# Two-layer transformer: attention gated by ternary and routed-expert FFN outputs

A Trainium2 kernel in raw Bass, and a series of changes to it. Each change is traced through the code, then its result is given.

Each attention stage walks 64 chunks, one per head and block of 512 queries, in 8 steps of two 128-key tiles. Tensor builds the score tiles in `st`, the look-ahead score blocks in `jb` for the row maxima two chunks ahead, the value products in `ov` and the probability sums in `su`. The row maximum enters the scores through row `DH` of `qb` against a row of `-MAXROW` in `kb`. Scalar applies `Exp` into the four `prob` slots that lie in `k.xn` and `k.xnT`, Vector and Pool form the remainders, and `copy_out` saves `ov` and `su` for `project` in the next chunk. Counting semaphores such as `st_ready`, `exp_done`, `pv_done`, `ov_saved` and `proj_ready` order the engines.

## The inputs

The reference program's inputs, by name, type and shape:

~~~text
L0_attn_x: float32 [1, 2048, 128]
L0_attn_kernel: float32 [3, 16, 128, 64]
L0_attn_WO: float32 [1, 1024, 128]
L0_ffn_W1: float32 [512, 128]
L0_ffn_b1: float32 [512]
L0_ffn_W2: float32 [128, 512]
L0_ffn_b2: float32 [128]
L1_attn_qkv_w: float32 [3072, 128]
L1_attn_out_w: float32 [128, 1024]
L1_attn_bias_p: float32 [16, 1, 1]
L1_attn_bias_a: float32 [16, 1, 1]
L1_attn_rope_freqs: float32 [32]
L1_ffn_Wr: float32 [128, 8]
L1_ffn_br: float32 [8]
L1_ffn_ln_g: float32 [128]
L1_ffn_ln_b: float32 [128]
L1_ffn_W1: float32 [8, 128, 512]
L1_ffn_b1: float32 [8, 512]
L1_ffn_W2: float32 [8, 512, 128]
L1_ffn_b2: float32 [8, 128]
~~~

## The kernel

This version passes the check below. Parts that the changes do not touch are left out, as marked.

~~~python
import concourse.bass as bass
from concourse import mybir
from contextlib import ExitStack
F32 = mybir.dt.float32
F16 = mybir.dt.float16
BF16 = mybir.dt.bfloat16
ALU = mybir.AluOpType
ACT = mybir.ActivationFunctionType
AX = mybir.AxisListType
P = 128
D = 128
S = 2048
H = 16
DH = 64
NT = S // P
QC = 512
NC = S // QC
NCH = H * NC
KP = 2
NS = NT // KP
FF = 512
FT = FF // P
NE = 8
LN_EPS = 1e-05
TINY = 1e-30
MAXROW = P
RING = 4
LAG = 3
ROUND = 12582912.0
LINE = 2 * S
BW = S - P + S - QC + QC
AHEAD = 2
NJ = 16
ROW_STEP, OUT_STEPS = 1, (4, 5)
POOL_STEPS = ((0, 1, 5), tuple(range(NS)))
WINS, WIN_LEAD = 4, 2
LOADS = 6
class Memory:
    def __init__(self, nc, ctx):
        self.nc, self.ctx = nc, ctx
    def sb(self, name, shape, dt=F32):
        return self.ctx.enter_context(self.nc.sbuf_tensor(name, shape, dt))
    def ps(self, name, shape, dt=F32):
        return self.ctx.enter_context(self.nc.psum_tensor(name, shape, dt))
    def sem(self, name):
        return self.ctx.enter_context(self.nc.semaphore(name))
def is_zero(n):
    return isinstance(n, int) and n == 0
def apart(eng, sem):
    eng.wait_ge(sem, 1)
def flat(ap):
    return ap.rearrange("p a b -> p (a b)")
def constants_stage(nc, k, x):
    with ExitStack() as ctx:
        m = Memory(nc, ctx)
        zeroed, made, loaded = m.sem("c_zeroed"), m.sem("c_made"), m.sem("c_loaded")
        block = ctx.enter_context(nc.Block())
        @block.sync
        def _(sp):
            sp.dma_start(k.x[:, :, :], x.rearrange("a (t p) m -> p (a t) m", p=P)).then_inc(loaded, 16)
            sp.wait_ge(loaded, 16)
        @block.gpsimd
        def _(pool):
            nc.gpsimd.memset(k.ident[:, :], 0.0).then_inc(zeroed, 1)
            nc.gpsimd.memset(k.ones[:, :], 1.0)
            nc.gpsimd.memset(k.ones32[:, :], 1.0 / 32)
            pool.wait_ge(zeroed, 1)
            nc.gpsimd.affine_select(out=k.ident[:, :], in_=k.ident[:, :], compare_op=ALU.not_equal, fill=1.0,
                                    base=0, pattern=[[-1, P]], channel_multiplier=1)
def layernorm_stage(nc, k, tag, src, dst, dstT, affine=None):
    with ExitStack() as ctx:
        m = Memory(nc, ctx)
        stats, mv = m.sb(tag + "stats", [P, NT, 6]), m.sb(tag + "mv", [P, NT, 2])
        std, rstd = m.sb(tag + "std", [P, NT]), m.sb(tag + "rstd", [P, NT])
        tp = m.ps(tag + "tp", [P, 4, 4, P])
        stats_done, mv_done, var_done = m.sem(tag + "stats_done"), m.sem(tag + "mv_done"), m.sem(tag + "var_done")
        std_done, rstd_done, tile_done = m.sem(tag + "std_done"), m.sem(tag + "rstd_done"), m.sem(tag + "tile_done")
        turned, copied, scaled = m.sem(tag + "turned"), m.sem(tag + "copied"), m.sem(tag + "scaled")
        block = ctx.enter_context(nc.Block())
        @block.vector
        def _(ve):
            for t in range(NT):
                nc.vector.bn_stats(stats[:, t, :], src[:, t, :]).then_inc(stats_done, 1)
            for t in range(NT):
                ve.wait_ge(stats_done, t + 1)
                nc.vector.bn_aggr(mv[:, t, :], stats[:, t, :]).then_inc(mv_done, 1)
            ve.wait_ge(mv_done, NT)
            nc.vector.tensor_scalar(std[:, :], mv[:, :, 1], LN_EPS, None, ALU.add).then_inc(var_done, 1)
            ve.wait_ge(std_done, 1)
            nc.vector.reciprocal(rstd[:, :], std[:, :]).then_inc(rstd_done, 1)
            ve.wait_ge(rstd_done, 1)
            for t in range(NT):
# ... lines 93 to 96 left out
                else:
                    gain, shift = affine
                    ins.then_inc(scaled, 1)
                    ve.wait_ge(scaled, 2 * t + 1)
                    nc.vector.tensor_tensor(dst[:, t, :], dst[:, t, :], gain, ALU.mult).then_inc(scaled, 1)
                    ve.wait_ge(scaled, 2 * t + 2)
                    nc.vector.tensor_tensor(dst[:, t, :], dst[:, t, :], shift, ALU.add).then_inc(tile_done, 1)
        @block.tensor
        def _(pe):
            for t in range(NT):
                pe.wait_ge(tile_done, t + 1)
                nc.tensor.transpose(tp[:, t // 4, t % 4, :], dst[:, t, :], k.ident[:, :]).then_inc(turned, 1)
        @block.scalar
        def _(act):
            act.wait_ge(var_done, 1)
            nc.scalar.activation(std[:, :], std[:, :], ACT.Sqrt).then_inc(std_done, 1)
            for g in range(4):
                act.wait_ge(turned, 4 * g + 4)
                nc.scalar.activation(dstT[:, 4 * g * P:4 * (g + 1) * P], flat(tp[:, g, :, :]), ACT.Copy)\
                   .then_inc(copied, 1)
def ternary_ffn_stage(nc, k, W1, b1, W2, b2, gate):
    with ExitStack() as ctx:
# ... lines 119 to 133 left out
        def _(sp):
            sp.dma_start(w[:, 0, :].rearrange("p (j m) -> p j m", m=D),
                         W1.rearrange("(j p) m -> p j m", p=P)).then_inc(loaded, 16)
            sp.dma_start(w[:, 1, :], W2).then_inc(loaded, 16)
            sp.dma_start(bias1[:, :], b1.rearrange("(j p) -> p j", p=P),
                         allow_slow_non_contiguous=True).then_inc(loaded, 16)
            sp.dma_start(bias2[:, :], b2.rearrange("(a d) -> a d", a=1)).then_inc(loaded, 16)
        @block.scalar
        def _(act):
            act.wait_ge(loaded, 64)
            for i in range(2):
                nc.scalar.activation(mag[:, i, :], w[:, i, :], ACT.Abs).then_inc(mags, 1)
            for i in range(2):
                act.wait_ge(turned, i + 1)
                nc.scalar.activation(wT[:, i, :], ps[:, 1 + i, :], ACT.Copy).then_inc(copied, 1)
            for j in range(FT):
                for c in range(NC):
                    n = NC * j + c
                    act.wait_ge(up, n + 1)
                    nc.scalar.activation(hT[:, j, c * QC:(c + 1) * QC], ps[:, n % 4, :], ACT.Gelu,
                                         bias=bias1[:, j:j + 1]).then_inc(act_done, 1)
            for g in range(NT // 4):
                act.wait_ge(down, g + 1)
                nc.scalar.activation(flat(gate[:, 4 * g:4 * g + 4, :]), ps[:, 4 + g, :], ACT.Silu).then_inc(gated, 1)
# ... lines 158 to 179 left out
        def _(pe):
            pe.wait_ge(chain, 2)
            nc.tensor.matmul(ps[:, 0, 0:2], k.ones[:, 0:P], part[:, :], start=True, stop=True).then_inc(summed, 1)
            for i in range(2):
                pe.wait_ge(scaled, i + 1)
                for j in range(FT):
                    last = nc.tensor.transpose(ps[:, 1 + i, j * P:(j + 1) * P], t[:, i, j * P:(j + 1) * P],
                                               k.ident[:, :])
                last.then_inc(turned, 1)
            pe.wait_ge(copied, 2)
            for j in range(FT):
# ... lines 191 to 197 left out
            for q in range(NT):
# ... lines 199 to 203 left out
                if q % 4 == 3:
                    last.then_inc(down, 1)
def peak_of_weights(nc, ve, link, w, n, hi, lo, amax):
    for i in range(n):
# ... lines 208 to 215 left out
        def _(sp):
            for i in range(3):
                sp.dma_start(w[:, i, :].rearrange("p (h d) -> p h d", h=H),
                             W[i].rearrange("h m d -> m h d")).then_inc(loaded, 16)
            for half in range(2):
                sp.dma_start(k.wo[half * DH:(half + 1) * DH, :, :],
                             Wo[0].rearrange("(d h) m -> d h m", h=H)).then_inc(loaded, 16)
            sp.wait_ge(loaded, 80)
def turn_weights_stage(nc, k, w, Wqkv, Wo):
    with ExitStack() as ctx:
        m = Memory(nc, ctx)
        NW = 3 * H * DH // P
# ... lines 228 to 231 left out
        NG = (NW + H) // 4
        block = ctx.enter_context(nc.Block())
        @block.sync
        def _(sp):
            sp.dma_start(raw[:, :, :], Wqkv.rearrange("(t p) m -> p t m", p=P)).then_inc(loaded, 16)
            for half in range(2):
                sp.dma_start(out2[:, :, half, :], Wo.rearrange("m (h d) -> m h d", h=H)).then_inc(loaded_o, 16)
        @block.tensor
        def _(pe):
            pe.wait_ge(loaded, 16)
            for g in range(NG):
                if g == NW // 4:
                    pe.wait_ge(loaded_o, 32)
                if g >= 8:
                    pe.wait_ge(copied, g - 7)
                for q in range(4):
                    t = 4 * g + q
                    src = raw[:, t, :] if t < NW else out2[:, t - NW, :, :].rearrange("p a d -> p (a d)")
                    last = nc.tensor.transpose(ps[:, g % 8, q, :], src, k.ident[:, :])
                last.then_inc(turned, 1)
        @block.scalar
        def _(act):
            for g in range(NG):
                act.wait_ge(turned, g + 1)
                n = 4 * g
                if n < NW:
                    i, at = n // 8, (n % 8) * P
                    dst = w[:, i, at:at + 4 * P]
                else:
                    dst = flat(k.wo[:, n - NW:n - NW + 4, :])
                nc.scalar.activation(dst, flat(ps[:, g % 8, :, :]), ACT.Copy).then_inc(copied, 1)
TWO_PI_PARTS = (6.28125, 2029.0 / 2**20, 2 * 3.141592653589793 - 6.28125 - 2029.0 / 2**20)
HALF_PI = 1.5707963267948966
PI_INSIDE = 3.1415925
# ... lines 266 to 275 left out
        def _(sp):
            for q in range(P // 32):
                sp.dma_start(freq[32 * q:32 * q + 32, :], freqs.rearrange("(d a) -> d a", a=1),
                             allow_slow_non_contiguous=True).then_inc(loaded, 16)
        @block.gpsimd
        def _(pool):
            nc.gpsimd.iota(pos[:, :], pattern=[[1, S]], base=0, channel_multiplier=0).then_inc(counted, 1)
# ... lines 283 to 306 left out
        def _(act):
            for i in range(2):
                act.wait_ge(reduced, i + 1)
                nc.scalar.activation(table[:, i, :], table[:, i, :], ACT.Sin).then_inc(done_, 1)
# ... lines 311 to 320 left out
        def _(sp):
            sp.dma_start(p[:, :], bias_p.rearrange("h a b -> h (a b)"),
                         allow_slow_non_contiguous=True).then_inc(loaded, 16)
            sp.dma_start(a[:, :], bias_a.rearrange("h a b -> h (a b)"),
                         allow_slow_non_contiguous=True).then_inc(loaded, 16)
            sp.wait_ge(biased, 1)
            sp.dma_start(k.bias_line, dist[:, :]).then_inc(stored, 16)
            sp.wait_ge(stored, 16)
        @block.gpsimd
        def _(pool):
            nc.gpsimd.iota(ints[:, :], pattern=[[1, LINE]], base=-(S - 1), channel_multiplier=0).then_inc(counted, 1)
# ... lines 332 to 349 left out
        def _(act):
            act.wait_ge(ready, 1)
            nc.scalar.activation(dist[:, :], dist[:, :], ACT.Abs).then_inc(logged, 1)
            act.wait_ge(logged, 1)
            nc.scalar.activation(dist[:, :], dist[:, :], ACT.Ln, scale=a[:, 0:1], bias=k.ones[0:H, 0:1])\
               .then_inc(logged, 1)
def qkv_stage(nc, k, layer, w, softmax_scale, rope=None):
    rotate = rope is not None
    with ExitStack() as ctx:
# ... lines 359 to 365 left out
        NB = 4
# ... lines 367 to 374 left out
        NV = NT
# ... lines 376 to 378 left out
        def _(sp):
            for n in range(2 * (H // 2)):
                pr, i = divmod(n, 2)
                sp.wait_ge(high, NV + 2 * n + 2)
                sp.wait_ge(low, NV + 2 * n + 2)
                sp.dma_start(k.qk_high[i, pr], oh[:, n % 2, :]).then_inc(stored[n % 2], 16)
                sp.dma_start(k.qk_low[i, pr], ol[:, n % 2, :]).then_inc(stored[n % 2], 16)
            for b in range(2):
                sp.wait_ge(stored[b], 32 * (H // 2))
        @block.vector
        def _(ve):
# ... lines 390 to 399 left out
            link(nc.vector.tensor_scalar(peak[:, :], peak[:, :], TINY, None, ALU.max))
            nc.vector.tensor_scalar(diag[:, :], k.ident[0:3, 0:3], peak[:, 0:1], None, ALU.mult).then_inc(scaled, 1)
            ve.wait_ge(peaked, 1)
            link(nc.vector.tensor_copy(bc[:, :], ps[:, 1, 0:3]))
# ... lines 404 to 406 left out
            for i in (2, 0, 1):
                nc.vector.tensor_scalar(w[:, i, :], w[:, i, :], inv[:, i:i + 1], None, ALU.mult).then_inc(wready, 1)
            if rotate:
                ve.wait_ge(wready, 3)
                wq = w[:, 0:2, :].rearrange("p i (h r d) -> p (i h) r d", h=H, r=2)
                wp = wsw[:, :, :].rearrange("p i (h r d) -> p (i h) r d", h=H, r=2)
                nc.vector.tensor_scalar(wp[:, :, 0, :], wq[:, :, 1, :], -1.0, None, ALU.mult).then_inc(wready, 1)
                nc.vector.tensor_copy(wp[:, :, 1, :], wq[:, :, 0, :]).then_inc(wready, 1)
            nc.vector.tensor_scalar(flat(k.wo[:, :, :]), flat(k.wo[:, :, :]), bc[:, 2:3], None, ALU.mult)
# ... lines 416 to 427 left out
            for j, (pr, i, half) in enumerate(pairs):
                if rotate:
# ... lines 430 to 432 left out
                    if j >= 2:
                        ve.wait_ge(low, NV + j - 1)
                    nc.vector.tensor_tensor(t1[:, t, :], ps[:, 2 * t, :], rope[:, 0, sl], ALU.mult).then_inc(prod, 1)
                    nc.vector.tensor_tensor(t2[:, t, :], ps[:, 2 * t + 1, :], rope[:, 1, sl], ALU.mult)\
                      .then_inc(prod, 1)
# ... lines 438 to 450 left out
        def _(act):
            for n in range(NV):
                act.wait_ge(job, n + 1)
                nc.scalar.activation(k.va[:, n, :, 0, :], ps[:, n % NB, :].rearrange("p (h d) -> p h d", h=H),
                                     ACT.Copy).then_inc(high, 1)
            for j, (pr, i, half) in enumerate(pairs):
                n = NV + j
# ... lines 458 to 463 left out
                else:
                    act.wait_ge(job, n + 1)
                    src = ps[:, n % NB, :]
                nc.scalar.activation(oh[:, b, half * 1024:(half + 1) * 1024], src, ACT.Copy).then_inc(high, 1)
        if rotate:
            @block.gpsimd
            def _(pool):
                for j in range(len(pairs)):
                    pool.wait_ge(prod, 2 * j + 2)
                    nc.gpsimd.tensor_tensor(t1[:, j % 2, :], t1[:, j % 2, :], t2[:, j % 2, :], ALU.add)\
                      .then_inc(rot, 1)
        @block.tensor
        def _(pe):
            pe.wait_ge(scaled, 1)
            nc.tensor.transpose(ps[0:3, 0, 0:P], bc[:, :], k.ident[:, :]).then_inc(turned, 1)
            pe.wait_ge(scaled, 2)
            nc.tensor.matmul(ps[:, 1, 0:3], k.ones[0:3, 0:P], diag[:, :], start=True, stop=True).then_inc(peaked, 1)
            pe.wait_ge(wready, 1)
            for n in range(NV):
                if n >= NB:
                    pe.wait_ge(low, n - NB + 1)
                for c in range(2):
                    last = nc.tensor.matmul(ps[:, n % NB, c * 512:(c + 1) * 512], k.xnT[:, n * P:(n + 1) * P],
                                            w[:, 2, c * 512:(c + 1) * 512], start=True, stop=True)
                last.then_inc(job, 1)
            pe.wait_ge(wready, 5 if rotate else 3)
            for j, (pr, i, half) in enumerate(pairs):
                if rotate:
# ... lines 492 to 495 left out
                    for c in range(2):
                        q0 = half * 1024 + c * 512
                        for u, mat in enumerate((w, wsw)):
                            last = nc.tensor.matmul(ps[:, 2 * (j % 2) + u, c * 512:(c + 1) * 512],
                                                    mat[:, i, pr * P:(pr + 1) * P], k.xnT[:, q0:q0 + 512],
                                                    start=True, stop=True)
                    last.then_inc(job, 1)
                    continue
                n = NV + j
                pe.wait_ge(low, n - NB + 1)
                for c in range(2):
                    q0 = half * 1024 + c * 512
                    last = nc.tensor.matmul(ps[:, n % NB, c * 512:(c + 1) * 512], w[:, i, pr * P:(pr + 1) * P],
                                            k.xnT[:, q0:q0 + 512], start=True, stop=True)
                last.then_inc(job, 1)
def attention_stage(nc, k, layer, bias=False):
    with ExitStack() as ctx:
        m = Memory(nc, ctx)
        g = f"a{layer}_"
        qa = m.sb(g + "qa", [P, 2 * S], F16)
        ka = m.sb(g + "ka", [P, 2 * S], F16)
        qb = m.sb(g + "qb", [DH + 1, 2 * S], F16)
        kb = m.sb(g + "kb", [DH + 1, 2 * S], F16)
        room = [flat(k.xn[:, :, :]), k.xnT[:, :]]
        prob = [room[r // 2][:, (r % 2) * KP * QC:(r % 2 + 1) * KP * QC] for r in range(RING)]
        rem = m.sb(g + "rem", [P, RING, KP * QC], F16)
        osb, ssb = m.sb(g + "osb", [P, QC]), m.sb(g + "ssb", [P, QC])
        mx = m.sb(g + "mx", [P, 4, 4])
        m4 = m.sb(g + "m4", [P, 4])
        rs = m.sb(g + "rs", [P, 2, 2])
        st = m.ps(g + "st", [P, 2, QC])
        jb = m.ps(g + "jb", [P, 2, 512])
        xb = m.ps(g + "xb", [P, 2, 512])
        ov = m.ps(g + "ov", [P, QC])
        su = m.ps(g + "su", [P, QC])
        if bias:
            tab = m.sb(g + "tab", [P, 2 * BW])
            win = m.sb(g + "win", [P, WINS, 1024], BF16)
            junk = m.sb(g + "junk", [P, 2, 512], BF16)
            beat = m.sb(g + "beat", [1, 2])
        pool_steps = POOL_STEPS[layer]
        vec_steps = tuple(s for s in range(NS) if s not in pool_steps)
        ones_set = m.sem(g + "ones_set")
        loaded = m.sem(g + "loaded")
        max_ready, max_done = m.sem(g + "max_ready"), m.sem(g + "max_done")
        m4_done = m.sem(g + "m4_done")
        row_ready, row_done = m.sem(g + "row_ready"), m.sem(g + "row_done")
        st_ready, exp_done = m.sem(g + "st_ready"), m.sem(g + "exp_done")
        rem_vec, rem_pool = m.sem(g + "rem_vec"), m.sem(g + "rem_pool")
        pv_done = m.sem(g + "pv_done")
        ov_saved, su_saved = m.sem(g + "ov_saved"), m.sem(g + "su_saved")
        proj_ready, proj_done = m.sem(g + "proj_ready"), m.sem(g + "proj_done")
        rs_done = m.sem(g + "rs_done")
        win_done = m.sem(g + "win_done")
        added = m.sem(g + "added")
        st_read = added if bias else exp_done
        loads = LOADS + (1 if bias else 0)
        block = ctx.enter_context(nc.Block())
        def cols(n):
            return (n % (2 * NC)) * QC
        def head(n):
            if isinstance(n, int):
                return n // NC
            return nc.s_assert_within(n >> (NC.bit_length() - 1), 0, H - 1,
                                      skip_runtime_bounds_check_because="chunks are numbered below heads * NC")
        def slot(n):
            return head(n) % 2
# ... lines 563 to 572 left out
        def _(sp):
            def load(h, place):
                at = place * S
                for dst, which, store in ((qa[0:DH], 0, k.qk_high), (qa[DH:P], 0, k.qk_low), (qb[0:DH], 0, k.qk_high),
                                          (ka[0:DH], 1, k.qk_high), (ka[DH:P], 1, k.qk_high), (kb[0:DH], 1, k.qk_low)):
                    src = store[which].rearrange("a p s -> (a p) s")[bass.ds(h * DH, DH), :]
                    sp.dma_start(dst[:, bass.ds(at, S)], src).then_inc(loaded, 16)
                if bias:
                    sp.dma_start(tab[:, bass.ds(place * BW, BW)], k.bias_rows(h)).then_inc(loaded, 16)
            load(0, 0)
            sp.wait_ge(loaded, 16 * loads)
# ... lines 584 to 588 left out
        class Tensor:
            eng = nc.tensor
            def maxima(self, m_, j):
                pe = nc.tensor
                if j >= 2 or not is_zero(m_):
                    pe.wait_ge(max_done, NJ * m_ + j - 1)
                if bias and j % 2 == 0:
                    pe.wait_ge(win_done, NS * m_ + j // 2 + 1)
                apart(pe, ones_set)
                queries = qa[:, bass.ds(cols(m_) + (j // 4) * P, P)]
                nc.tensor.matmul(jb[:, j % 2, :], queries,
                                        ka[:, bass.ds(head_cols(m_) + (j % 4) * 512, 512)],
                                        start=True, stop=True).then_inc(max_ready, 1)
            def row(self, m_):
                pe = nc.tensor
                pe.wait_ge(m4_done, m_ + 1)
                for t in range(4):
                    last = nc.tensor.matmul(xb[0:1, 0, t * P:(t + 1) * P], m4[:, t:t + 1], k.ident[:, :],
                                            start=True, stop=True)
                last.then_inc(row_ready, 1)
            def value(self, n, s, u):
                pe = nc.tensor
                if u == 1:
                    self.value_products(n, s, u)
                    return
                if s in pool_steps:
                    pe.wait_ge(rem_pool, len(pool_steps) * n + pool_steps.index(s) + 1)
                else:
                    pe.wait_ge(rem_vec, len(vec_steps) * n + vec_steps.index(s) + 1)
                if s == 0 and not is_zero(n):
                    pe.wait_ge(ov_saved, n)
                apart(pe, ones_set)
                self.value_products(n, s, u)
            def value_products(self, n, s, u):
# ... lines 623 to 636 left out
                for i, moving in enumerate(parts):
                    last = nc.tensor.matmul(su[32 * i:32 * i + 32, :], k.ones32[:, :], moving,
                                            start=(s == 0), stop=(s == NS - 1))
                last.then_inc(pv_done, 1)
            def project(self, n, e):
                pe = nc.tensor
                if e == 0:
                    pe.wait_ge(su_saved, n + 1)
                wo = flat(k.wo[:, :, :])
                for t in range(2):
                    nc.tensor.matmul(xb[:, e, 2 * P + t:2 * P + t + 1], ssb[:, (2 * e + t) * P:(2 * e + t + 1) * P],
                                     k.ones[:, 0:1], start=(t == 0), stop=True, skip_group_check=True)
                for t in range(2):
                    last = nc.tensor.matmul(xb[:, e, t * P:(t + 1) * P], osb[:, (2 * e + t) * P:(2 * e + t + 1) * P],
                                            wo[:, bass.ds(head(n) * D, D)], start=False, stop=True,
                                            skip_group_check=True)
                last.then_inc(proj_ready, 1)
            def chunk(self, n, first=False, ahead=True, more=True):
                pe = nc.tensor
                pe.wait_ge(row_done, n + 1)
                if ahead:
                    pe.wait_ge(loaded, 16 * loads * (head(n + AHEAD) + 1))
                for s in range(NS):
                    for t in range(KP):
                        kt = KP * s + t
                        if not (first and kt < 2):
                            pe.wait_ge(st_read, NT * n + kt - 1)
                        apart(pe, ones_set)
                        o = st[:, t, :]
                        nc.tensor.matmul(o, ka[:, bass.ds(head_cols(n) + kt * P, P)], qa[:, bass.ds(cols(n), QC)],
                                         start=True, stop=False)
                        nc.tensor.matmul(o, kb[:, bass.ds(head_cols(n) + kt * P, P)], qb[:, bass.ds(cols(n), QC)],
                                         start=False, stop=True).then_inc(st_ready, 1)
                        if ahead:
                            self.maxima(n + AHEAD, KP * s + t)
                        if t == 0 and s >= LAG:
                            self.value(n, s - LAG, t)
                        elif t == 0 and not first:
                            self.value(n - 1, NS + s - LAG, t)
                    if s == ROW_STEP and not (isinstance(n, int) and n == NCH - 1):
                        if not first:
                            pe.wait_ge(proj_done, 2 * (n - 1) + 1)
                        self.row(n + 1)
                    if s in OUT_STEPS and not first:
                        e = OUT_STEPS.index(s)
                        if e == 0 and not (isinstance(n, int) and n == NCH - 1):
                            pe.wait_ge(row_done, n + 2)
                        self.project(n - 1, e)
                    if s >= LAG:
                        self.value(n, s - LAG, 1)
                    elif not first:
                        self.value(n - 1, NS + s - LAG, 1)
        @block.tensor
        def _(pe):
            emit = Tensor()
            pe.wait_ge(ones_set, 1)
            pe.wait_ge(loaded, 16 * loads)
            for c in range(AHEAD):
                for j in range(NJ):
                    emit.maxima(c, j)
                if c == 0:
                    emit.row(0)
            body(emit)
            for s in range(NS - LAG, NS):
                for t in range(KP):
                    emit.value(NCH - 1, s, t)
            pe.wait_ge(proj_done, 2 * (NCH - 1) + 1)
            for e in range(2):
                emit.project(NCH - 1, e)
        class Scalar:
            eng = nc.scalar
            def row(self, m_):
                act = nc.scalar
                act.wait_ge(row_ready, m_ + 1)
                apart(act, ones_set)
                nc.scalar.activation(qb[DH:DH + 1, bass.ds(cols(m_), QC)], xb[0:1, 0, :], ACT.Copy,
                                     scale=1.0 / MAXROW).then_inc(row_done, 1)
            def copy_out(self, n):
                act = nc.scalar
                act.wait_ge(pv_done, NS * (n + 1))
                if not is_zero(n):
                    act.wait_ge(proj_ready, 2 * n)
                nc.scalar.activation(osb[:, :], ov[:, :], ACT.Copy).then_inc(ov_saved, 1)
                nc.scalar.activation(ssb[:, :], su[:, :], ACT.Copy).then_inc(su_saved, 1)
            def window(self, m_, s):
                act = nc.scalar
                if s >= WINS or not is_zero(m_):
                    act.wait_ge(max_done, NJ * m_ + 2 * (s - WINS) + 2)
                elif s == 0:
                    act.wait_ge(loaded, 16 * loads)
                apart(act, ones_set)
                q, half = s // 2, s % 2
                off = (m_ % NC) * QC + q * P + (1 - half) * 1024
                nc.scalar.activation(win[:, s % WINS, ::-1], tab[:, bass.ds(slot(m_) * BW + off, 1024)], ACT.Copy,
                                     scale=k.unit[:, 0:1]).then_inc(win_done, 1)
            def chunk(self, n, first=False, ahead=True, more=True):
                act = nc.scalar
                for s in range(NS):
                    if s == ROW_STEP and not (isinstance(n, int) and n == NCH - 1):
                        self.row(n + 1)
                    if not bias and not (first and s < RING):
                        act.wait_ge(pv_done, NS * n + s - RING + 1)
                    for t in range(KP):
                        room_ = prob[s % RING][:, t * QC:(t + 1) * QC]
                        if bias:
                            act.wait_ge(added, NT * n + KP * s + t + 1)
                            nc.scalar.activation(room_, room_, ACT.Exp).then_inc(exp_done, 1)
                        else:
                            act.wait_ge(st_ready, NT * n + KP * s + t + 1)
                            nc.scalar.activation(room_, st[:, t, :], ACT.Exp, scale=k.sscale[:, 0:1])\
                               .then_inc(exp_done, 1)
                    if bias and ahead and s + WIN_LEAD < NS:
                        self.window(n + AHEAD, s + WIN_LEAD)
                    if bias and more and s + WIN_LEAD >= NS:
                        if s + WIN_LEAD == NS:
                            act.wait_ge(loaded, 16 * loads * (head(n + AHEAD + 1) + 1))
                        self.window(n + AHEAD + 1, s + WIN_LEAD - NS)
                    if s == LAG - 1 and not first:
                        self.copy_out(n - 1)
        @block.scalar
        def _(act):
            emit = Scalar()
            if bias:
                for c in range(AHEAD):
                    for s in range(NS):
                        emit.window(c, s)
                    if c == 0:
                        emit.row(0)
                for s in range(WIN_LEAD):
                    emit.window(AHEAD, s)
            else:
                emit.row(0)
            body(emit)
            emit.copy_out(NCH - 1)
        class Vector:
            eng = nc.vector
            def maxima(self, m_, j):
                ve = nc.vector
                ve.wait_ge(max_ready, NJ * m_ + j + 1)
                out = mx[:, j // 4, j % 4:j % 4 + 1]
                if bias:
                    nc.vector.memset(beat[:, j % 2:j % 2 + 1], 0.0)
                    nc.vector.tensor_tensor_reduce(
                        out=junk[:, j % 2, :], in0=jb[:, j % 2, :], in1=win[:, (j // 2) % WINS, (j % 2) * 512:(j % 2 + 1) * 512],
                        scale=1.0, scalar=-3.0e38, op0=ALU.add, op1=ALU.max, accum_out=out).then_inc(max_done, 1)
                else:
                    nc.vector.reduce_max(out, jb[:, j % 2, :], AX.X).then_inc(max_done, 1)
            def merge(self, m_):
                ve = nc.vector
                ve.wait_ge(max_done, NJ * m_ + NJ)
                if not is_zero(m_):
                    ve.wait_ge(row_ready, m_)
                nc.vector.tensor_reduce(m4[:, :], mx[:, :, :], AX.X, ALU.max).then_inc(m4_done, 1)
                ve.wait_ge(m4_done, m_ + 1)
            def accumulate(self, n, e):
                ve = nc.vector
                ve.wait_ge(proj_ready, 2 * n + e + 1)
                nc.vector.reciprocal(rs[:, e, :], xb[:, e, 2 * P:2 * P + 2]).then_inc(rs_done, 1)
                ve.wait_ge(rs_done, 2 * n + e + 1)
                apart(ve, ones_set)
                acc = flat(k.acc[:, :, :])
                for t in range(2):
                    a = acc[:, bass.ds((n % NC) * QC + (2 * e + t) * D, D)]
                    last = nc.vector.scalar_tensor_tensor(a, xb[:, e, t * P:(t + 1) * P], rs[:, e, t:t + 1], a,
                                                          ALU.mult, ALU.add)
                last.then_inc(proj_done, 1)
            def add_bias(self, n, s, t, first):
                ve = nc.vector
                if t == 0 and not (first and s < RING):
# ... lines 806 to 810 left out
                nc.vector.scalar_tensor_tensor(prob[s % RING][:, t * QC:(t + 1) * QC][:, ::-1], st[:, t, ::-1],
                                               k.sscale[:, 0:1], window, ALU.mult, ALU.add).then_inc(added, 1)
            def remainder(self, n, s, first):
                ve = nc.vector
                ve.wait_ge(exp_done, NT * n + KP * (s + 1))
# ... lines 816 to 819 left out
                nc.vector.tensor_tensor(rem[:, r, :], prob[r], high, ALU.subtract).then_inc(rem_vec, 1)
            def chunk(self, n, first=False, ahead=True, more=True):
                for s in range(NS):
                    if bias:
# ... lines 824 to 839 left out
        def _(ve):
            nc.vector.memset(kb[DH:DH + 1, :], -float(MAXROW)).then_inc(ones_set, 1)
            nc.vector.memset(flat(k.acc[:, :, :]), 0.0).then_inc(proj_done, 1)
            ve.wait_ge(proj_done, 1)
            emit = Vector()
            for c in range(AHEAD):
                for j in range(NJ):
                    emit.maxima(c, j)
                emit.merge(c)
            body(emit)
            if NS - 1 in vec_steps:
                emit.remainder(NCH - 1, NS - 1, False)
            for e in range(2):
                emit.accumulate(NCH - 1, e)
        class Pool:
            eng = nc.gpsimd
            def chunk(self, n, first=False, ahead=True, more=True):
                pool = nc.gpsimd
                for s in pool_steps:
                    pool.wait_ge(exp_done, NT * n + KP * (s + 1))
                    if not (first and s < RING):
                        pool.wait_ge(pv_done, NS * n + s - RING + 1)
                    r = s % RING
                    high = prob[r].bitcast(BF16).rearrange("p (n t) -> p n t", t=2)[:, :, 1]
                    nc.gpsimd.tensor_tensor(rem[:, r, :], prob[r], high, ALU.subtract).then_inc(rem_pool, 1)
        @block.gpsimd
        def _(pool):
            body(Pool())
def combine_stage(nc, k, layer, gate, out=None):
    with ExitStack() as ctx:
        m = Memory(nc, ctx)
# ... lines 871 to 873 left out
        def _(ve):
            for t in range(NT):
                nc.vector.tensor_tensor(k.acc[:, t, :], k.acc[:, t, :], gate[:, t, :], ALU.mult).then_inc(prod, 1)
            for t in range(NT):
                ve.wait_ge(prod, t + 1)
                nc.vector.tensor_tensor(k.x[:, t, :], k.x[:, t, :], k.acc[:, t, :], ALU.add).then_inc(summed, 1)
        if out is not None:
            @block.sync
            def _(sp):
                o = out.rearrange("a (t p) m -> p (a t) m", p=P)
                for q in range(4):
                    sp.wait_ge(summed, 4 * q + 4)
                    sp.dma_start(o[:, 4 * q:4 * q + 4, :], k.x[:, 4 * q:4 * q + 4, :]).then_inc(stored, 16)
                sp.wait_ge(stored, 64)
# ... lines 888 to 902 left out
                def _(sp):
                    sp.dma_start(gain[:, :], t["L1_ffn_ln_g"].partition_broadcast(P)).then_inc(loaded, 16)
                    sp.dma_start(shift[:, :], t["L1_ffn_ln_b"].partition_broadcast(P)).then_inc(loaded, 16)
                    sp.wait_ge(loaded, 32)
            layernorm_stage(nc, k, "n2_", k.xn, k.acc, nT, affine=(gain[:, :], shift[:, :]))
        expert_products_stage(nc, k, t, nT, onehot, oneT, prob)
def router_stage(nc, k, t, onehot, oneT, prob):
    with ExitStack() as ctx:
# ... lines 911 to 922 left out
        def _(sp):
            sp.dma_start(wr[:, :], t["L1_ffn_Wr"]).then_inc(loaded, 16)
            sp.dma_start(br[:, :], t["L1_ffn_br"].rearrange("(a e) -> a e", a=1)).then_inc(loaded, 16)
        @block.gpsimd
        def _(pool):
            nc.gpsimd.iota(ranki[:, :, :], pattern=[[0, NT], [-1, NE]], base=NE, channel_multiplier=0)\
              .then_inc(counted, 1)
        @block.tensor
        def _(pe):
            pe.wait_ge(loaded, 32)
            for q in range(NT):
                nc.tensor.matmul(ps[:, q, :], k.xnT[:, q * P:(q + 1) * P], wr[:, :], start=(q == 0), stop=False,
                                 skip_group_check=True)
                last = nc.tensor.matmul(ps[:, q, :], k.ones[0:1, 0:P], br[:, :], start=False, stop=True,
                                        skip_group_check=True)
            last.then_inc(made, 1)
            pe.wait_ge(chosen, 1)
            for q in range(NT):
                last = nc.tensor.transpose(tp[:, q // 4, (q % 4) * P:(q % 4 + 1) * P], onehot[:, q, :], k.ident[:, :])
            last.then_inc(turned, 1)
# ... lines 943 to 966 left out
        def _(act):
            act.wait_ge(shifted, 1)
            nc.scalar.activation(e[:, :, :], e[:, :, :], ACT.Exp).then_inc(exped, 1)
            act.wait_ge(turned, 1)
            for c in range(4):
                nc.scalar.activation(oneT[:, c * 512:(c + 1) * 512], tp[:, c, :], ACT.Copy).then_inc(copied, 1)
def expert_products_stage(nc, k, t, nT, onehot, oneT, prob):
    with ExitStack() as ctx:
# ... lines 975 to 991 left out
        def _(sp):
            sp.dma_start(w1[:, :, :], t["L1_ffn_W1"].rearrange("e m f -> m e f")).then_inc(loaded, 16)
            sp.dma_start(b1[:, :], t["L1_ffn_b1"]).then_inc(loaded, 16)
            sp.dma_start(b2[:, :], t["L1_ffn_b2"]).then_inc(loaded, 16)
            for j in range(FT):
                sp.dma_start(w2[:, j, :, :], t["L1_ffn_W2"][:, j * P:(j + 1) * P, :].rearrange("e f d -> f e d"))\
                  .then_inc(loaded, 16)
        @block.tensor
        def _(pe):
# ... lines 1001 to 1010 left out
            for c in range(NC):
                pe.wait_ge(maskd, NE * (c + 1))
                for j in range(FT):
# ... lines 1014 to 1018 left out
                    for e in range(NE):
                        last = nc.tensor.matmul(up[:, n % 2, :], w1[:, e, j * P:(j + 1) * P], masked[:, c % 2, e, :],
                                                start=False, stop=(e == NE - 1))
                    last.then_inc(up_done, 1)
                if c + 1 < NC:
                    masks(c + 1)
                pe.wait_ge(relu_done, FT * (c + 1))
                for q in range(4):
# ... lines 1027 to 1030 left out
                    for half in range(2):
                        for j in range(FT):
                            last = nc.tensor.matmul(
                                dn[:, half, :], hT[:, c % 2, j, q * P:(q + 1) * P],
                                w2[:, j, 4 * half:4 * half + 4, :].rearrange("p e d -> p (e d)"),
                                start=(j == 0), stop=(j == FT - 1))
                    last.then_inc(dn_done, 1)
        @block.vector
        def _(ve):
            nc.vector.tensor_copy(pick[:, :, :], k.ident[0:NE, 0:NE].unsqueeze(2).broadcast_to([NE, NE, P]))\
              .then_inc(picked, 1)
            def mask(c):
                for e in range(NE):
                    n = NE * c + e
                    ve.wait_ge(spread, n + 1)
                    nc.vector.tensor_tensor(masked[:, c % 2, e, :], mk[:, n % 2, :], nT[:, c * QC:(c + 1) * QC],
                                            ALU.mult).then_inc(maskd, 1)
            mask(0)
            done = 0
# ... lines 1050 to 1070 left out
        def _(act):
            for c in range(NC):
                if c >= 2:
                    act.wait_ge(dn_done, 4 * (c - 1))
                for j in range(FT):
                    n = FT * c + j
                    act.wait_ge(up_done, n + 1)
                    nc.scalar.activation(hT[:, c % 2, j, :], up[:, n % 2, :], ACT.Relu).then_inc(relu_done, 1)
            for n in range(NT):
                act.wait_ge(sum_done, n + 1)
                nc.scalar.activation(k.gate[:, n, :], y[:, n, :], ACT.Silu, scale=prob[:, n:n + 1]).then_inc(gated, 1)
class Shared:
    pass
def build(nc, t, out):
    with ExitStack() as ctx:
        m = Memory(nc, ctx)
        k = Shared()
        k.x = m.sb("x", [P, NT, D])
        k.xn = m.sb("xn", [P, NT, D])
        k.xnT = m.sb("xnT", [D, S])
        k.acc = m.sb("acc", [P, NT, D])
        k.gate = m.sb("gate", [P, NT, D])
        k.va = m.sb("va", [P, NT, H, 2, DH], F16)
        k.wo = m.sb("wo", [P, H, D])
        k.sscale = m.sb("sscale", [P, 1])
        k.ident = m.sb("ident", [P, P])
        k.ones, k.ones32 = m.sb("ones", [P, P]), m.sb("ones32", [P, 32], F16)
        k.qk_high = nc.dram_tensor("qk_high", (2, H // 2, P, S), F16, kind="Internal").ap()
        k.qk_low = nc.dram_tensor("qk_low", (2, H // 2, P, S), F16, kind="Internal").ap()
        k.unit = m.sb("unit", [P, 1])
        k.bias_line = nc.dram_tensor("bias_line", (H, LINE), F32, kind="Internal").ap()
        def bias_rows(h):
            rows = bass.AP(k.bias_line.tensor, 0, [[LINE, H], [1, P], [1, BW]])
            return rows[bass.ds(h, 1)].rearrange("a p w -> (a p) w")
        k.bias_rows = bias_rows
        constants_stage(nc, k, t["L0_attn_x"])
        layernorm_stage(nc, k, "n0_", k.x, k.xn, k.xnT)
        ternary_ffn_stage(nc, k, t["L0_ffn_W1"], t["L0_ffn_b1"], t["L0_ffn_W2"], t["L0_ffn_b2"], k.gate)
        with nc.sbuf_tensor("w0", [P, 3, H * DH], F32) as w:
            load_weights_stage(nc, k, w, t["L0_attn_kernel"], t["L0_attn_WO"])
            qkv_stage(nc, k, 0, w, 1.0 / (DH * DH * H))
# ... lines 1112 to 1115 left out
        with nc.sbuf_tensor("w1", [P, 3, H * DH], F32) as w, nc.sbuf_tensor("rope", [P, 2, S], F32) as table:
# ... lines 1117 to 1122 left out
_INS = ['L0_attn_x', 'L0_attn_kernel', 'L0_attn_WO', 'L0_ffn_W1', 'L0_ffn_b1', 'L0_ffn_W2', 'L0_ffn_b2',
        'L1_attn_qkv_w', 'L1_attn_out_w', 'L1_attn_bias_p', 'L1_attn_bias_a', 'L1_attn_rope_freqs',
        'L1_ffn_Wr', 'L1_ffn_br', 'L1_ffn_ln_g', 'L1_ffn_ln_b', 'L1_ffn_W1', 'L1_ffn_b1', 'L1_ffn_W2', 'L1_ffn_b2']
def kernel(**inputs):
# ... lines 1127 to 1132 left out
    for name in _INS:
        a = _np.ascontiguousarray(inputs[name])
        arrays[f"in_{name}"] = a
        args[name] = nc.dram_tensor(f"in_{name}", a.shape, _mybir.dt.from_np(a.dtype), kind="ExternalInput").ap()
    out = nc.dram_tensor("out_0", (1, S, D), F32, kind="ExternalOutput").ap()
# ... lines 1138 to 1141 left out
~~~

## The check

Each version is built for the chip and then run in the instruction-level simulator with its race detector on. The run must end, and the outputs must be finite and agree with the reference within bounds. A version can fail by a data race (a PSUM bank conflict among them), a semaphore race, a deadlock, NaN or inf, wrong values, a read of memory that it has not written, or a refusal by the build. The simulator fills memory that was never written with NaN and refuses most reads of bytes that still belong to an earlier tile.

## Change 1, to the kernel above

~~~diff
--- before.py
+++ after.py
@@ -66,7 +66,9 @@
             nc.gpsimd.memset(k.ones32[:, :], 1.0 / 32)
             pool.wait_ge(zeroed, 1)
             nc.gpsimd.affine_select(out=k.ident[:, :], in_=k.ident[:, :], compare_op=ALU.not_equal, fill=1.0,
-                                    base=0, pattern=[[-1, P]], channel_multiplier=1)
+                                    base=0, pattern=[[-1, P]], channel_multiplier=1).then_inc(made, 1)
+            pool.wait_ge(made, 1)
+            nc.gpsimd.tensor_copy(k.ident16[:, :], k.ident[:, :])
 def layernorm_stage(nc, k, tag, src, dst, dstT, affine=None):
     with ExitStack() as ctx:
         m = Memory(nc, ctx)
@@ -521,7 +523,7 @@
         rem = m.sb(g + "rem", [P, RING, KP * QC], F16)
         osb, ssb = m.sb(g + "osb", [P, QC]), m.sb(g + "ssb", [P, QC])
         mx = m.sb(g + "mx", [P, 4, 4])
-        m4 = m.sb(g + "m4", [P, 4])
+        m4, m4h = m.sb(g + "m4", [P, 4]), m.sb(g + "m4h", [P, 4], F16)
         rs = m.sb(g + "rs", [P, 2, 2])
         st = m.ps(g + "st", [P, 2, QC])
         jb = m.ps(g + "jb", [P, 2, 512])
@@ -538,7 +540,7 @@
         ones_set = m.sem(g + "ones_set")
         loaded = m.sem(g + "loaded")
         max_ready, max_done = m.sem(g + "max_ready"), m.sem(g + "max_done")
-        m4_done = m.sem(g + "m4_done")
+        merged, m4_done = m.sem(g + "merged"), m.sem(g + "m4_done")
         row_ready, row_done = m.sem(g + "row_ready"), m.sem(g + "row_done")
         st_ready, exp_done = m.sem(g + "st_ready"), m.sem(g + "exp_done")
         rem_vec, rem_pool = m.sem(g + "rem_vec"), m.sem(g + "rem_pool")
@@ -603,7 +605,7 @@
                 pe = nc.tensor
                 pe.wait_ge(m4_done, m_ + 1)
                 for t in range(4):
-                    last = nc.tensor.matmul(xb[0:1, 0, t * P:(t + 1) * P], m4[:, t:t + 1], k.ident[:, :],
+                    last = nc.tensor.matmul(xb[0:1, 0, t * P:(t + 1) * P], m4h[:, t:t + 1], k.ident16[:, :],
                                             start=True, stop=True)
                 last.then_inc(row_ready, 1)
             def value(self, n, s, u):
@@ -669,9 +671,9 @@
                                          start=False, stop=True).then_inc(st_ready, 1)
                         if ahead:
                             self.maxima(n + AHEAD, KP * s + t)
-                        if t == 0 and s >= LAG:
+                        if t == 0 and s > LAG:
                             self.value(n, s - LAG, t)
-                        elif t == 0 and not first:
+                        elif t == 0 and s < LAG and not first:
                             self.value(n - 1, NS + s - LAG, t)
                     if s == ROW_STEP and not (isinstance(n, int) and n == NCH - 1):
                         if not first:
@@ -682,6 +684,8 @@
                         if e == 0 and not (isinstance(n, int) and n == NCH - 1):
                             pe.wait_ge(row_done, n + 2)
                         self.project(n - 1, e)
+                    if s == LAG:
+                        self.value(n, 0, 0)
                     if s >= LAG:
                         self.value(n, s - LAG, 1)
                     elif not first:
@@ -709,8 +713,8 @@
                 act = nc.scalar
                 act.wait_ge(row_ready, m_ + 1)
                 apart(act, ones_set)
-                nc.scalar.activation(qb[DH:DH + 1, bass.ds(cols(m_), QC)], xb[0:1, 0, :], ACT.Copy,
-                                     scale=1.0 / MAXROW).then_inc(row_done, 1)
+                nc.scalar.activation(qb[DH:DH + 1, bass.ds(cols(m_), QC)], xb[0:1, 0, :], ACT.Copy)\
+                   .then_inc(row_done, 1)
             def copy_out(self, n):
                 act = nc.scalar
                 act.wait_ge(pv_done, NS * (n + 1))
@@ -745,14 +749,14 @@
                             act.wait_ge(st_ready, NT * n + KP * s + t + 1)
                             nc.scalar.activation(room_, st[:, t, :], ACT.Exp, scale=k.sscale[:, 0:1])\
                                .then_inc(exp_done, 1)
+                    if s == LAG - 1 and not first:
+                        self.copy_out(n - 1)
                     if bias and ahead and s + WIN_LEAD < NS:
                         self.window(n + AHEAD, s + WIN_LEAD)
                     if bias and more and s + WIN_LEAD >= NS:
                         if s + WIN_LEAD == NS:
                             act.wait_ge(loaded, 16 * loads * (head(n + AHEAD + 1) + 1))
                         self.window(n + AHEAD + 1, s + WIN_LEAD - NS)
-                    if s == LAG - 1 and not first:
-                        self.copy_out(n - 1)
         @block.scalar
         def _(act):
             emit = Scalar()
@@ -786,8 +790,10 @@
                 ve.wait_ge(max_done, NJ * m_ + NJ)
                 if not is_zero(m_):
                     ve.wait_ge(row_ready, m_)
-                nc.vector.tensor_reduce(m4[:, :], mx[:, :, :], AX.X, ALU.max).then_inc(m4_done, 1)
-                ve.wait_ge(m4_done, m_ + 1)
+                nc.vector.tensor_reduce(m4[:, :], mx[:, :, :], AX.X, ALU.max).then_inc(merged, 1)
+                ve.wait_ge(merged, m_ + 1)
+                apart(ve, ones_set)
+                nc.vector.tensor_scalar(m4h[:, :], m4[:, :], 1.0 / MAXROW, None, ALU.mult).then_inc(m4_done, 1)
             def accumulate(self, n, e):
                 ve = nc.vector
                 ve.wait_ge(proj_ready, 2 * n + e + 1)
@@ -1093,7 +1099,7 @@
         k.va = m.sb("va", [P, NT, H, 2, DH], F16)
         k.wo = m.sb("wo", [P, H, D])
         k.sscale = m.sb("sscale", [P, 1])
-        k.ident = m.sb("ident", [P, P])
+        k.ident, k.ident16 = m.sb("ident", [P, P]), m.sb("ident16", [P, P], F16)
         k.ones, k.ones32 = m.sb("ones", [P, P]), m.sb("ones32", [P, 32], F16)
         k.qk_high = nc.dram_tensor("qk_high", (2, H // 2, P, S), F16, kind="Internal").ap()
         k.qk_low = nc.dram_tensor("qk_low", (2, H // 2, P, S), F16, kind="Internal").ap()
~~~

The change scales the merged row maxima in Vector's `merge` into an F16 `m4h`, transposes them with `ident16`, drops the scale in Scalar's `row`, issues `value(n, 0, 0)` later within step `LAG`, and runs `copy_out` before `window`. Two things are to be checked: whether `merged`, `m4_done` and `row_ready` order all uses of `m4` and `m4h`, and whether `value(n, 0, 0)` starts `ov` only after `ov_saved`.

`merge` writes `m4` with `tensor_reduce`, which raises `merged`. `ve.wait_ge(merged, m_ + 1)` stands before the `tensor_scalar` that reads `m4` and writes `m4h`, and keeps later maxima off `mx`. `m4_done` rises with `m4h`. Tensor's `row` waits for `m_ + 1` of it, reads `m4h` in four matmuls and raises `row_ready` on the last. The next `merge` waits for `row_ready` before it rewrites either tile, so every use is ordered. The factor is 2**-7 and the F16 identity passes values unchanged, so `qb` still holds m/128.

`value(n, 0, 0)` keeps `pe.wait_ge(ov_saved, n)` ahead of its products. Scalar's `copy_out(n - 1)`, at step 2, raises `ov_saved` to n once `pv_done` is 8n, which Tensor completes in its step 2. Until then Scalar needs `st_ready` 16n + 6 and `row_ready` n + 2, both issued in Tensor's steps 0 to 2.

Before its wait Tensor needs tiles 4 and 5 read and, in layer 1, windows 0 to 3, which Scalar issues by its step 1. `window(n + 2, 4)` may follow `copy_out`, since Tensor first needs it for `maxima(n + 2, 8)` in step 4, and no wait depends on itself.

Verdict: it passes the check.

Result: the version passed the check.

## Change 2, to the kernel above

~~~diff
--- before.py
+++ after.py
@@ -709,8 +709,8 @@
                 act = nc.scalar
                 act.wait_ge(row_ready, m_ + 1)
                 apart(act, ones_set)
-                nc.scalar.activation(qb[DH:DH + 1, bass.ds(cols(m_), QC)], xb[0:1, 0, :], ACT.Copy,
-                                     scale=1.0 / MAXROW).then_inc(row_done, 1)
+                nc.scalar.activation(qb[DH:DH + 1, bass.ds(cols(m_), QC)], xb[0:1, 0, :], ACT.Copy)\
+                   .then_inc(row_done, 1)
             def copy_out(self, n):
                 act = nc.scalar
                 act.wait_ge(pv_done, NS * (n + 1))
~~~

The change removes the scale `1.0 / MAXROW` from the activation in Scalar's `row`, so `xb` is copied into row `DH` of `qb` as it stands. Two things are to be checked: whether row `DH` of `qb` times the `-MAXROW` row of `kb` subtracts the shift the scores need, and whether the sums in `su` stay nonzero and finite for the reciprocal in `accumulate`.

`merge` leaves the row maxima m in `m4`, Tensor's `row` transposes them against `k.ident`, and `xb` holds m. Row `DH` of `qb` now takes m itself, while `kb[DH:DH + 1, :]` is set to -128. The matmul of `kb` with `qb` therefore adds -128m to every score of the row in place of -m. The shift is 128 times too large.

`Exp` sees the score multiplied by `k.sscale`, in layer 1 with the bias added. Let L be `k.sscale` times m. A shift of m leaves a row's largest exponent at about 0; the surplus of -127m moves it to about -127L. fp32 overflows above e**88.7, so a row with L below -0.7 makes `Exp` write inf into `room_`, a slice of `prob` that lies in `k.xn` for step 0, and `su` sums inf. A row with L above 0.9 gives zero for every key, so `su` is zero and its reciprocal is infinite.

Layer 0 scales by `1.0 / (DH * DH * H)`, but no printed line holds the 32768 row maxima of each layer inside that narrow band. `Exp` stands ahead of the sums and of `accumulate`, and its step 0 writes to `k.xn`, so the infinities of an overflowing row appear first in its output in `k.xn`.

Verdict: it produces NaN or inf.

Result: the version produced NaN or inf.

~~~text
NonfiniteError: dt.float32@xn_set:[[2048, 128], [1, 512]]_acted has 29512 nonfinite elements, 45.03173828125%
~~~

## Change 3, on top of change 1

~~~diff
--- before.py
+++ after.py
@@ -671,9 +671,9 @@
                                          start=False, stop=True).then_inc(st_ready, 1)
                         if ahead:
                             self.maxima(n + AHEAD, KP * s + t)
-                        if t == 0 and s > LAG:
+                        if t == 0 and s >= LAG:
                             self.value(n, s - LAG, t)
-                        elif t == 0 and s < LAG and not first:
+                        elif t == 0 and not first:
                             self.value(n - 1, NS + s - LAG, t)
                     if s == ROW_STEP and not (isinstance(n, int) and n == NCH - 1):
                         if not first:
@@ -684,8 +684,6 @@
                         if e == 0 and not (isinstance(n, int) and n == NCH - 1):
                             pe.wait_ge(row_done, n + 2)
                         self.project(n - 1, e)
-                    if s == LAG:
-                        self.value(n, 0, 0)
                     if s >= LAG:
                         self.value(n, s - LAG, 1)
                     elif not first:
~~~

The change issues `value(n, 0, 0)` between the two score tiles of step `LAG` again, and keeps the F16 row path and the `copy_out` call ahead of `window`. Two things are to be checked: whether Scalar can reach `copy_out(n - 1)` and raise `ov_saved` without work that Tensor issues after its wait in `value(n, 0, 0)`, and whether each `value` call is issued exactly once per step.

In step 3 Tensor issues tile 6, then waits in `value(n, 0, 0)` for `ov_saved` n; tile 7 comes after. Scalar raises `ov_saved` in `copy_out(n - 1)` at its step 2, directly behind the `Exp` of tile 5. To get there it needs `st_ready` 16n + 6, and Tensor has issued 16n + 7. It needs `row_ready` n + 2 in step 1, which Tensor's step 1 supplies. In layer 1 it issues windows 2 and 3, whose `max_done` waits concern maxima of chunk n + 1. `copy_out` itself waits for `pv_done` 8n, reached when `value(n - 1, 7, 1)` ends Tensor's step 2, and for `proj_ready` 2(n - 1), from the preceding chunk. Nothing comes from behind Tensor's wait.

For `t == 0` the test `s >= LAG` issues `value(n, 0, 0)` to `value(n, 4, 0)` in steps 3 to 7. The `elif` is reached at `t == 0` only for steps 0 to 2, where it issues steps 5 to 7 of chunk n - 1. The separate call at `s == LAG` is gone, and the `u` = 1 calls are unchanged. Each pair is issued exactly once.

Verdict: it passes the check.

Result: the version passed the check.
